# A change to a kernel

A Trainium2 kernel in raw Bass. Each change is traced through the code before it is run; then its result is given, and at the end why.

## The inputs

From the reference program:

~~~python
kernel_name = 'mk_gnn_preln_d4_gnn_r32_960b0e'
~~~

The reference program's inputs, by name, type and shape:

~~~text
x: float32 [3125, 64]
src: int32 [50000]
dst: int32 [50000]
edge_attr_32: float32 [50000, 32]
edge_type_16: int32 [50000]
edge_type_8: int32 [50000]
L0_gnn_weight: float32 [16, 64, 64]
L1_gnn_W_l: float32 [64, 64]
L1_gnn_b_l: float32 [64]
L1_gnn_W_r: float32 [64, 64]
L2_gnn_w1: float32 [160, 64]
L2_gnn_b1: float32 [64]
L2_gnn_w2: float32 [64, 64]
L2_gnn_b2: float32 [64]
L2_gnn_w3: float32 [128, 64]
L2_gnn_b3: float32 [64]
L2_gnn_w4: float32 [64, 64]
L2_gnn_b4: float32 [64]
L2_gnn_gamma: float32 [64]
L2_gnn_beta: float32 [64]
L3_gnn_rule_ids: int32 [4]
L3_gnn_W_r: float32 [8, 64, 64]
L3_gnn_Wq_w: float32 [64, 64]
L3_gnn_Wq_bias: float32 [64]
L3_gnn_Wk_w: float32 [192, 64]
L3_gnn_Wk_bias: float32 [64]
L3_gnn_rule_emb: float32 [32, 64]
L3_gnn_bias: float32 [64]
L3_gnn_ln_g: float32 [64]
L3_gnn_ln_b: float32 [64]
~~~

## The kernel

This version passes the check below. Parts that the changes do not touch are left out, as marked.

~~~python
import concourse.bass as bass
from concourse import mybir
from contextlib import ExitStack
P = 128
SG = 8
def network(nc, a, out, N, E):
    fp32, i32, bf16 = mybir.dt.float32, mybir.dt.int32, mybir.dt.bfloat16
    ALU, ACT = mybir.AluOpType, mybir.ActivationFunctionType
    AX = mybir.AxisListType.X
    PE_ = mybir.EngineType.PE
    SP_ = mybir.EngineType.SP
    DVE_, ACT_ = mybir.EngineType.DVE, mybir.EngineType.Activation
    D = a["x"].shape[1]
    ED = a["edge_attr_32"].shape[1]
    R0 = a["L0_gnn_weight"].shape[0]
    R3 = a["L3_gnn_W_r"].shape[0]
    NR = a["L3_gnn_rule_ids"].shape[0]
    TE = -(-E // P)
    TN = -(-N // P)
    SLOTS = -(-(TE + TN - 1) // (2 * SG)) * 2 * SG
    G = SLOTS // SG
    SC = -(-SLOTS // P)
    NT = TN + 1
    assert NT % 2 == 0 and SLOTS - (TE + TN - 1) <= 1 and G % 2 == 0
    M = NT // 2
    C = NT * D
# ... lines 27 to 30 left out
    with ctx:
# ... lines 32 to 41 left out
        table1_d = dram("table1", (NT * P, D))
# ... lines 43 to 47 left out
        W = D + 1
        PIECES = (16, 16, 12, 8)
# ... lines 50 to 52 left out
        flat = sb("flat", [P, SLOTS * D])
        values = flat[:, 0:2 * P * W].rearrange("p (s d) -> p s d", d=W)
        taken = [0]
        def early(rows_, shape, dt=fp32):
# ... lines 57 to 65 left out
                return x
# ... lines 67 to 72 stand in the diff
        iota_slot = sb("iota_slot", [P, SC])
# ... lines 74 to 79 left out
        w0 = early(P, [R0, D])
# ... lines 81 to 90 left out
        wr3 = sb("wr3", [P, R3, D])
# ... lines 92 to 101 left out
        rel_key = sb("rel_key", [P, R3, D])
        def row(name, t0=0, t1=NT):
# ... lines 104 to 116 left out
        tile_idx0 = early(P, [TE], i32)
        tile_idx1 = early(P, [TE], i32)
        tile_idx3 = sb("tile_idx3", [P, TE], i32)
# ... lines 120 to 124 left out
        uvT = sb("uvT", [P, 3 * C])
# ... lines 126 to 134 left out
        qn_room = sb("qn", [P, (NT - 1) * (D + NR) + P])
# ... lines 136 to 139 left out
        TG = -(-TE // SG)
        TRING = PLACES // SG
        got0 = got.rearrange("p (t d) -> p t d", d=W)
        assert TRING * SG >= TN + 4 * SG and PLACES * W >= 6 * SC * P and TE <= SC * P
        tile_pack = got[:, 0:3 * SC * P].bitcast(i32).rearrange("p (a c k) -> p a c k", a=3, c=SC)
        tile_work = got[:, 3 * SC * P:6 * SC * P].rearrange("p (a c k) -> p a c k", a=3, c=SC)
        oh = sb("oh", [P, 2, SG, P])
        drow = sb("drow", [P, 2, SG, P], bf16)
        ohT = sb("ohT", [P, 2, SG, P])
# ... lines 149 to 152 left out
        msg = sb("msg", [P, 2, SG, D])
        stage = early(P, [4, R0 * D])
        ea_rows = stage.rearrange("p b k -> p (b k)")
# ... lines 156 to 161 stand in the diff
        work = [early(P, [SC, P]) for _ in range(3)]
        drel_rows = early(P, [SC, P // 2]).bitcast(bf16)
        ps = ctx.enter_context(nc.psum_tensor("ps", [P, 4096], fp32))
        acc = ps[:, 0:2048]
        aux = ps[:, 2048:4096]
# ... lines 167 to 189 left out
        rescale = sb("rescale", [P, NT])
# ... lines 191 to 197 stand in the diff
        wqk = early(P, [2 * NR])
        bqk = early(P, [NR])
# ... lines 200 to 204 left out
        HALVES = ((0, 16), (16, NT))
        assert 8 < M <= 16 and M * P + 2 * NR * M <= 2048
        def pair(name):
            return paired[:, PAIRS.index(name), :]
        def part(x, t0, t1):
            return x[:, t0:t1, :]
# ... lines 211 to 228 left out
        room = [ps[:, 2048 + 512 * k:2048 + 512 * (k + 1)] for k in range(4)]
        def tiles(x):
            return x[:, 0:C].rearrange("p (t d) -> p t d", t=NT)
        S = {}
        def s(name):
            if name not in S:
                S[name] = sem(name)
            return S[name]
        for name in ("init", "const", "scratch", "x_in", "weights", "dst_in", "dve"):
            s(name)
        tile_gat = [s(f"tiles_gathered{b}") for b in range(TRING)]
# ... lines 240 to 254 left out
        def slot_places3(engine, g):
            return loaded(engine, slot_row[0:1, g, 2, :], (PLACES - 1) * 2 * D)
        def tiles_in(k):
            return min(SG, TE - k * SG)
# ... lines 259 to 270 stand in the diff
            for g in range(G):
# ... lines 272 to 293 left out
        for q in range(2):
            hf = slice(q * D, (q + 1) * D)
# ... lines 296 to 318 left out
        def _(sp):
# ... lines 320 to 324 left out
            sp.wait_ge(s("init"), INIT)
# ... lines 326 to 332 stand in the diff
            dflat = dst_d.rearrange("t k -> (t k)")
            sp.dma_start(dflat[1:E + 1].rearrange("(p k) -> p k", k=E // 16), a["dst"].rearrange("(p k) -> p k", k=E // 16)).then_inc(s("scratch"), 16)
            for j, name in enumerate(("src", "dst", "edge_type_16", "edge_type_8")):
                sp.dma_start(pack_d[0:TE - 1, j * P:(j + 1) * P], a[name][0:full].rearrange("(t k) -> t k", k=P)).then_inc(s("scratch"), 16)
                sp.dma_start(pack_d[TE - 1:TE, j * P:j * P + ELAST], a[name][full:E].unsqueeze(0)).then_inc(s("scratch"), 16)
            for j, f in enumerate((zero_i, fill_i, zero_i, zero_i)):
                sp.dma_start(pack_d[TE - 1:TE, j * P + ELAST:(j + 1) * P], f[0:1, 0:P - ELAST]).then_inc(s("scratch"), 16)
            for q in range(2):
                sp.dma_start(w0[q * D:(q + 1) * D], a["L0_gnn_weight"].rearrange("r i o -> i r o")).then_inc(s("w0_in"), 16)
            def table_out(l, n, b, table):
                sp.wait_ge(s("tabA"), NT * l + n + 1)
                sp.wait_ge(s("tabB"), NT * l + n + 1)
                sp.dma_start(table[bass.ds(n * P, P), :], stage[:, b, :]).then_inc(tab[b], 16)
# ... lines 346 to 351 stand in the diff
                sp.dma_start(d, w).then_inc(s("weights"), 16)
            sp.dma_start(ea_d[0:E, :].rearrange("(p k) d -> p (k d)", p=16), a["edge_attr_32"].rearrange("(p k) d -> p (k d)", p=16)).then_inc(s("ea_scratch"), 16)
            sp.dma_start(ea_d[E:TE * P, :].rearrange("n d -> (n d)").unsqueeze(0), zeros[0:1, :].unsqueeze(1).broadcast_to([1, (TE * P - E) * ED // 512, 512])).then_inc(s("ea_scratch"), 16)
# ... lines 355 to 357 left out
            sp.wait_ge(s("tile_work"), 1)
            sp.dma_start(src_d.rearrange("(c p) k -> p c k", p=P), src_rows).then_inc(s("src_out"), 16)
            sp.wait_ge(s("src_out"), 16)
            sp.wait_ge(s("drel_out"), 16 * SC)
# ... lines 362 to 371 stand in the diff
            sp.wait_ge(s("tables_made"), 1)
# ... lines 373 to 382 left out
            def drow_in(k, g, b):
                sp.wait_ge(s("ohT"), k * G + g + 1)
                sp.dma_start(drow[:, b], drel_d[bass.ds(g * SG, SG), :].rearrange("t k -> (t k)").unsqueeze(0).broadcast_to([P, SG * P])
                             .rearrange("p (s k) -> p s k", s=SG)).then_inc(drows[b], 16)
            sp.wait_ge(s("ea_slot_out"), 16 * SC)
# ... lines 388 to 393 stand in the diff
            sp.wait_ge(s("x_done"), 1)
            sp.dma_start(out[0:HALVES[0][1] * P, :].rearrange("(t p) d -> p t d", p=P), part(xs, *HALVES[0])).then_inc(s("stored"), 16)
            sp.wait_ge(s("x_done"), 2)
            sp.dma_start(out[HALVES[1][0] * P:(TN - 1) * P, :].rearrange("(t p) d -> p t d", p=P), xs[:, HALVES[1][0]:TN - 1, :]).then_inc(s("stored"), 16)
# ... lines 398 to 400 left out
        def _(pool):
            nc.gpsimd.iota(iota_n[:], pattern=[[1, P]], base=0, channel_multiplier=0, allow_small_or_imprecise_dtypes=True).then_inc(s("const"), 1)
# ... lines 403 to 407 left out
            nc.gpsimd.memset(ident[:], 0.0).then_inc(s("ident0"), 1)
# ... lines 409 to 413 left out
            pool.dma_start(dflat[0:1].unsqueeze(0), fill_i[0:1, 0:1]).then_inc(s("scratch_fill"), 16)
            pool.dma_start(dflat[E + 1:(TE + 1) * P].unsqueeze(0), fill_i[0:1, 0:(TE + 1) * P - E - 1]).then_inc(s("scratch_fill"), 16)
# ... lines 416 to 419 left out
            for c in range(SC):
                n = min(P, SLOTS - START[c])
                at_ = bass.IndirectOffsetOnAxis(ap=slot_ti[0:n, c:c + 1], axis=0)
# ... lines 423 to 433 stand in the diff
                if g >= TRING:
                    pool.wait_ge(s("used"), g - TRING + 3 + 3)
                gather_tiles(0, g, table0_d.rearrange("n (r d) -> (n r) d", d=D), lambda p: got0[:, p, 0:D], tile_idx0)
                if g in TAKE_EA:
# ... lines 438 to 441 left out
                    nc.gpsimd.indirect_dma_start(ea_rows[0:ROWS_OF[c], :], None, ea_d.rearrange("(t e) d -> t (e d)", e=P),
                                                 bass.IndirectOffsetOnAxis(ap=slot_ti[0:ROWS_OF[c], c:c + 1], axis=0)).then_inc(s("ea_taken"), 16)
# ... lines 444 to 466 stand in the diff
                gather_tiles(3, k, table3_d.rearrange("n (r d) -> (n r) d", d=2 * D), lambda p: got3[:, p, :], tile_idx3)
        @block.vector
        def _(dve):
            V = nc.vector
            chain = [0]
            def link(ins):
                chain[0] += 1
                ins.then_inc(s("dve"), 1)
                dve.wait_ge(s("dve"), chain[0])
# ... lines 476 to 508 left out
            def rectified():
                deviation()
                for t0, t1 in HALVES:
                    V.scalar_tensor_tensor(part(h, t0, t1), part(v, t0, t1), 0.0, each(std, t0, t1), ALU.max, ALU.mult).then_inc(s("h"), 1)
# ... lines 513 to 517 left out
            link(V.tensor_tensor(reach[:], reach_i[:], iota_tile[:], ALU.add))
# ... lines 519 to 524 stand in the diff
            dve.wait_ge(s("reach_row"), 1)
# ... lines 526 to 528 left out
            link(V.tensor_scalar(reach_i[:], slot_ti[:], PLACES - 1, None, ALU.bitwise_and))
# ... lines 530 to 541 stand in the diff
            V.tensor_copy(tile_work[:, 1], tile_pack[:, 0]).then_inc(s("tile_work"), 1)
            V.memset(qn_room[:, NT * QR:], 0.0)
# ... lines 544 to 557 left out
            for seg, other in ((seg_start, dprev), (seg_end, dnext)):
                link(V.tensor_tensor(seg[:], dst_, other, ALU.not_equal))
                link(V.tensor_tensor(seg[:], seg[:], valid[:], ALU.mult))
            for e, seg in enumerate((valid, seg_start)):
                link(V.scalar_tensor_tensor(masked, seg[:], -FAR, dst_, ALU.mult, ALU.add))
# ... lines 563 to 569 stand in the diff
                link(V.tensor_scalar(valid[:], valid[:], 2.0 * BIG, -BIG, ALU.mult, ALU.add))
                link(V.tensor_scalar(seg_start[:], seg_start[:], -BIG, None, ALU.mult))
                link(V.tensor_scalar(seg_end[:], seg_end[:], -BIG, None, ALU.mult))
# ... lines 573 to 579 left out
                link(V.tensor_scalar(aside[:, 1:2], slot_n[:, LAST:SC], float(PITCH), float(SHIFT), ALU.mult, ALU.add))
                link(V.tensor_tensor(aside[:, 1:2], aside[:, 1:2], aside[:, 0:1], ALU.subtract))
# ... lines 582 to 587 stand in the diff
                for e in range(2):
# ... lines 589 to 599 left out
            def onehots(g, b):
                for j in range(SG):
                    last = V.tensor_scalar(oh[:, b, j, :], iota_n[:], drel[:, bass.ds(g * SG + j, 1)], None, ALU.is_equal)
                last.then_inc(s("oh"), 1)
# ... lines 604 to 613 stand in the diff
                    m = TN // CH * q + c
# ... lines 615 to 621 left out
            def picked(q, b):
                dve.wait_ge(s("src_used"), BINS + TN // CH * (q + 1))
                first = ((q + 1) * 2 * SG + 2 * SG - PICK) % PLACES
                V.tensor_reduce(got0[:, first:first + PICK, 0:D], picked_ps[b].rearrange("p k a d -> p k d a"), AX, ALU.add).then_inc(s("picked"), 1)
# ... lines 626 to 637 left out
            dve.sem_inc(s("ohT"), 2)
# ... lines 639 to 645 left out
            def blocks(name, ps_):
                for q in range(2):
                    hf = slice(q * D, (q + 1) * D)
# ... lines 649 to 671 left out
            for q in range(2):
                hf = slice(q * D, (q + 1) * D)
# ... lines 674 to 681 left out
            for q in range(2):
                hf = slice(q * D, (q + 1) * D)
# ... lines 684 to 719 left out
                V.tensor_copy(part(u, t0, t1), part(tiles(acc), t0, t1)).then_inc(s("plain_table"), 1)
# ... lines 721 to 735 left out
            def step2(g, b, left):
# ... lines 737 to 741 left out
                place = slot_places(DVE_, g)
# ... lines 743 to 745 left out
            dve.sem_inc(s("edge_sum"), 1)
            before2(0, 0)
            groups(dve, step2)
            dve.wait_ge(s("used"), 2 + 3 * G)
            t0, t1 = HALVES[0]
            V.tensor_copy(part(u, t0, t1), part(tiles(acc), t0, t1)).then_inc(s("u"), 1)
            for k, (t0, t1) in enumerate(HALVES):
                dve.wait_ge(s("node_mm"), 13 + k)
                V.tensor_tensor(part(v, t0, t1), part(tiles(acc), t0, t1), part(pre2, t0, t1), ALU.add).then_inc(s("silu_in"), 1)
            for k, (t0, t1) in enumerate(HALVES):
                dve.wait_ge(s("node_mm"), 15 + k)
                V.tensor_tensor(part(v, t0, t1), part(tiles(acc), t0, t1), part(h, t0, t1), ALU.add).then_inc(s("centred"), 1)
            deviation(lambda: link(V.tensor_tensor(v, v, row("L2_gnn_gamma"), ALU.mult)))
            for t0, t1 in HALVES:
                link(V.tensor_tensor(part(v, t0, t1), part(v, t0, t1), each(std, t0, t1), ALU.mult))
# ... lines 761 to 766 stand in the diff
                V.tensor_tensor(stage[:, n % 4, :].rearrange("p (r q d) -> p r q d", q=2, d=D)[:, :, 1, :],
                                aux[:, n * D:(n + 1) * D].unsqueeze(1).broadcast_to([P, R3, D]), rel_key[:], ALU.add).then_inc(s("tabA"), 1)
            for k, (t0, t1) in enumerate(HALVES):
                dve.wait_ge(s("node_mm"), 19 + k)
# ... lines 771 to 783 stand in the diff
                V.tensor_copy(rule_e[:, lg * SG:(lg + 1) * SG, :].rearrange(both_halves, q=2), qr_ps[g % 2][:, :, :, D:QR])
# ... lines 785 to 788 left out
                V.tensor_reduce(base[:, g * SG:(g + 1) * SG], msg[:, 0], AX, ALU.add).then_inc(s("scored"), 1)
            def weights_of(w, b):
                dve.wait_ge(s("used"), 3 * G + w + 1)
                for j in range(SG):
                    last = V.tensor_scalar(oh[:, b % 2, j, :], iota_n[:], drel[:, bass.ds(w * SG + j, 1)], base[:, bass.ds(w * SG + j, 1)], ALU.is_equal, ALU.mult)
                last.then_inc(s("oh"), 1)
            def last_weights_of(k):
                w = FIRST[LAST] + k
                dve.wait_ge(s("used"), 3 * G + (w + 1 if k < 2 else FIRST[LAST] + 2 if k < 4 else w - 1))
                for j in range(SG):
                    last = V.tensor_scalar((oh, ohT)[k % 4 // 2][:, k % 2, j, :], iota_n[:], drel[:, bass.ds(w * SG + j, 1)], base[:, bass.ds(w * SG + j, 1)], ALU.is_equal, ALU.mult)
                last.then_inc(s("oh"), 1)
            def step3(c):
                def step(g, lg, b, left):
                    if left > 1:
                        before3(g + 1, (b + 1) % 2)
# ... lines 805 to 810 stand in the diff
                dve.wait_ge(s("sm_ps"), 4 * c + 1)
                link(V.tensor_tensor(top[0:n], room[0][0:n, 0:P], valid[0:n, c, :], ALU.min))
# ... lines 813 to 818 left out
                V.tensor_tensor_scan(carry_b[0:1, 0:n][:, ::-1], row_open[0:1, 1, c, 0:n][:, ::-1], room[2][0:1, 0:n][:, ::-1], -BIG, ALU.add, ALU.max).then_inc(s("sm"), 1)
# ... lines 820 to 824 left out
                dve.sem_inc(s("sm"), 1)
# ... lines 826 to 839 left out
                if c:
# ... lines 841 to 843 left out
                    dve.wait_ge(s("used"), 2 + 3 * G + FIRST[c])
# ... lines 845 to 847 left out
                dve.sem_inc(s("mixed"), 1)
            dve.sem_inc(s("scored"), 2)
# ... lines 850 to 855 stand in the diff
                last_weights_of(k)
            dve.wait_ge(s("used"), 2 + 4 * G)
            link(V.tensor_scalar(den[:], mixed[:, :, D], 1e-30, None, ALU.max))
            link(V.reciprocal(den[:], den[:]))
            for t0, t1 in HALVES:
                link(V.tensor_tensor(part(v, t0, t1), mixed[:, t0:t1, 0:D], each(den, t0, t1), ALU.mult))
                V.tensor_tensor(part(v, t0, t1), part(v, t0, t1), row("L3_gnn_bias", t0, t1), ALU.add).then_inc(s("centred"), 1)
            deviation(lambda: link(V.tensor_tensor(v, v, row("L3_gnn_ln_g"), ALU.mult)))
            for t0, t1 in HALVES:
                link(V.tensor_tensor(part(v, t0, t1), part(v, t0, t1), each(std, t0, t1), ALU.mult))
                link(V.tensor_tensor(part(v, t0, t1), part(v, t0, t1), row("L3_gnn_ln_b", t0, t1), ALU.add))
                V.scalar_tensor_tensor(part(xs, t0, t1), part(v, t0, t1), 0.0, part(xs, t0, t1), ALU.max, ALU.add).then_inc(s("x_done"), 1)
        @block.scalar
        def _(act):
            A = nc.scalar
# ... lines 871 to 879 left out
            def take_transposed(dest):
                for m in range(0, M, 4):
                    n = min(4, M - m)
                    act.wait_ge(s("T_ps"), moved[0] + 1)
                    A.copy(dest[:, m:m + n, :], tp[moved[0] % 2][:, 0:n * P].rearrange("p (m k) -> p m k", m=n)).then_inc(s("T_sb"), 1)
# ... lines 885 to 891 left out
            for n in range(NT):
# ... lines 893 to 896 left out
                if n >= EARLY:
                    act.wait_ge(s("tab_ps"), 2 * n + 1)
# ... lines 899 to 904 stand in the diff
# ... lines 905 to 938 left out
            act.wait_ge(s("used"), 2 + 3 * G)
            t0, t1 = HALVES[1]
            A.copy(part(u, t0, t1), part(tiles(acc), t0, t1)).then_inc(s("u_second"), 1)
            take_transposed(uT)
            for k, (t0, t1) in enumerate(HALVES):
                act.wait_ge(s("silu_in"), 1 + k)
                A.activation(part(u, t0, t1), part(v, t0, t1), ACT.Silu).then_inc(s("silu_out"), 1)
# ... lines 946 to 949 left out
            for n in range(NT):
                act.wait_ge(s("tab_ps"), 2 * NT + n + 1)
# ... lines 952 to 962 stand in the diff
                        to = padded_rows[:, lg * SG:(lg + 1) * SG, 0:D]
                    else:
                        to = values[:, START[c] % (2 * P) + lg * SG:START[c] % (2 * P) + (lg + 1) * SG, 0:D]
# ... lines 966 to 971 stand in the diff
                if c == LAST:
                    act.wait_ge(s("used"), 2 + 3 * G + FIRST[LAST - 1])
                    A.copy(flat[:, KEPT:KEPT + WIDE - W], zeros[:, 0:WIDE - W])
# ... lines 975 to 980 stand in the diff
                    A.activation(drop[:], drop[:], ACT.Exp, scale=float(D) ** -0.5).then_inc(s("drop"), 1)
                A.activation(prob[:, 0:n, :], prob[:, 0:n, :], ACT.Exp, scale=float(D) ** -0.5).then_inc(s("exp_out"), 1)
            root()
        @block.tensor
        def _(pe):
# ... lines 986 to 988 left out
            pe.sem_inc(s("used"), 2)
            pe.sem_inc(s("eaT_ps"), 2)
            pe.sem_inc(s("eb_ps"), 2)
            pe.sem_inc(s("qr_ps"), 2)
            pe.sem_inc(s("src_used"), BINS)
            pe.wait_ge(s("const"), 9)
            pe.wait_ge(s("reach"), 1)
# ... lines 996 to 1001 stand in the diff
# ... lines 1002 to 1018 left out
            def table_ps(l, n):
                hf = slice((n % 2) * D, (n % 2) * D + D)
# ... lines 1021 to 1031 left out
            def clear_sums():
                for c in range(4):
                    T.matmul(acc[:, 512 * c:512 * c + 512], zeros[:, 0:P], zeros[:], start=True, stop=True, skip_group_check=True)
# ... lines 1035 to 1050 left out
            def gathered_sums(l):
                pitch, shift, width = ((PITCH, SHIFT, W), (D, 0, D))[l]
# ... lines 1053 to 1061 stand in the diff
                            pe.wait_ge(s("picked"), 2 + g // 2)
                    for j in range(SG):
# ... lines 1064 to 1069 stand in the diff
            pe.wait_ge(s("w0_in"), 32)
# ... lines 1071 to 1084 left out
            pe.wait_ge(s("tile_work"), 1)
# ... lines 1086 to 1091 stand in the diff
            pe.wait_ge(s("tabA"), NT)
# ... lines 1093 to 1101 left out
            for e in range(2):
                T.transpose(aux[0:1, 1280 + P * e:1280 + P * (e + 1)], aside[:, e:e + 1], ident[:])
# ... lines 1104 to 1109 stand in the diff
            pe.wait_ge(s("T_sb"), moved[0])
# ... lines 1111 to 1184 left out
            pe.wait_ge(s("tabA"), 2 * NT)
# ... lines 1186 to 1191 stand in the diff
                for j in range(SG):
                    last = T.matmul(qr_ps[g % 2][:, j // 4, j % 4], ohT[:, b % 2, j, :], qn_room[:, bass.ds(n[j] * QR, P)], start=True, stop=True)
                last.then_inc(s("qr_ps"), 1)
            def weigh(w, lw, b, n=None):
                n = n or slot_tiles(PE_, w)
                pe.wait_ge(s("oh"), 3 * G + w + 1)
                pe.wait_ge(s("values"), w + 1)
# ... lines 1199 to 1201 left out
                last.then_inc(s("used"), 1)
            def step3(c):
                def step(g, lg, b, left):
# ... lines 1205 to 1210 stand in the diff
            def mix(c):
                n = ROWS_OF[c]
                pe.wait_ge(s("scored"), 2 + FIRST[c] + PIECES[c])
                T.transpose(room[0][0:n, 0:P], base[:, START[c]:START[c] + n], ident[:]).then_inc(s("sm_ps"), 1)
                pe.wait_ge(s("sm"), 3 * c + 1)
                T.transpose(room[1][0:1, 0:n], fore[0:n, P - 1:P], ident[0:n, 0:n])
                T.transpose(room[2][0:1, 0:n], back[0:n, 0:1], ident[0:n, 0:n]).then_inc(s("sm_ps"), 1)
                pe.wait_ge(s("sm"), 3 * c + 2)
                T.matmul(room[3][0:n, 0:1], carry_f[0:1, 0:n], ident[0:1, 0:1], start=True, stop=True)
                T.matmul(room[3][0:n, 1:2], carry_b[0:1, 1:n + 1], ident[0:1, 0:1], start=True, stop=True).then_inc(s("sm_ps"), 1)
                pe.wait_ge(s("sm"), 3 * c + 3)
                T.transpose(room[0][:, 0:n], top[0:n, :], ident[0:n, 0:n]).then_inc(s("sm_ps"), 1)
                if c:
# ... lines 1224 to 1232 stand in the diff
                w = FIRST[LAST] + k
                from_left = loaded(PE_, slot_aside[0:1, 0, k, :], ASIDE)
                at_ = loaded(PE_, slot_aside[0:1, 1, k, :], room_of(NT - 1))
                pe.wait_ge(s("oh"), 3 * G + w + 1)
                pe.wait_ge(s("values"), w + 1)
# ... lines 1238 to 1241 left out
                last.then_inc(s("used"), 1)
# ... lines 1243 to 1257 left out
~~~

## The check

Each version is built for the chip and then run in the instruction-level simulator with its race detector on. The run must end, and the outputs must be finite and agree with the reference within bounds. A version can fail by a data race, a semaphore race, a deadlock, NaN or inf, wrong values, a read of memory that it has not written, or a refusal by the build. The simulator fills memory that was never written with NaN and refuses most reads of bytes that still belong to an earlier tile.

## Change 1, to the kernel above

~~~diff
--- before.py
+++ after.py
@@ -67,6 +67,8 @@
             names = "abcd"[:len(shape)]
             return x.rearrange(f"p ({' '.join(names)}) -> p {' '.join(names)}", **dict(zip(names, shape)))
         PLACES = 64
+        WHOLE = (12, 16)
+        QR0 = D + NR
         got = early(P, [PLACES * W])
         ident = sb("ident", [P, P])
         iota_n = sb("iota_n", [P, P])
@@ -156,6 +158,13 @@
         assert P * ED == 4 * R0 * D
         base = sb("base", [P, SC * P])
         rule_e = sb("rule_e", [P, P, NR])
+        assert SG * WHOLE[0] <= P and 2 * WHOLE[0] * D <= NT * QR0 and 2 * WHOLE[0] * (R0 + 1) <= P * NR
+        ahead0 = qn_room[:, 0:2 * WHOLE[0] * D].rearrange("p (t d) -> p t d", d=D)
+        type0 = rule_e.rearrange("p s r -> p (s r)")[:, 0:2 * WHOLE[0] * R0].rearrange("p (t r) -> p t r", r=R0)
+        type0_i = rule_e.rearrange("p s r -> p (s r)")[:, 2 * WHOLE[0] * R0:2 * WHOLE[0] * (R0 + 1)].bitcast(i32).rearrange("p (k q) -> p k q", q=2)
+        sides = ohT.rearrange("p b j k -> p (b j k)").rearrange("p (q r d) -> p q r d", q=2, d=D)
+        aheadT0 = msg.rearrange("p b j d -> p (b j d)")[:, 0:2 * P].rearrange("p (b k) -> p b k", b=2)
+        assert 2 * R0 * D == 2 * SG * P
         pack = early(P, [SC, 4, P], i32)
         dprev = early(P, [SC, P], i32)
         dnext = early(P, [SC, P], i32)
@@ -191,7 +200,24 @@
         den = sb("den", [P, NT])
         prob = uvT[:, 0:P * NR].rearrange("p (s r) -> p s r", r=NR)
         prob_m = uvT[:, P * NR:2 * P * NR].rearrange("p (s r) -> p s r", r=NR)
+        assert WHOLE[1] <= PIECES[0] and 2 * WHOLE[1] <= 2 * P // R3 and 2 * P * NR + 2 * WHOLE[1] * D <= 2 * C
+        ahead3 = uvT[:, 2 * P * NR:2 * P * NR + 2 * WHOLE[1] * D].rearrange("p (t d) -> p t d", d=D)
+        oh_room = oh.rearrange("p b j k -> p (b j k)")
+        typeT = oh_room[:, 0:2 * P].rearrange("p (c k) -> p c k", c=2)
+        sides3 = oh_room[:, 256:256 + 2 * R3 * D].rearrange("p (q r d) -> p q r d", q=2, d=D)
+        type3_room = oh_room[:, 1280:1280 + 2 * P]
+        type3 = type3_room[:, 0:2 * WHOLE[1] * R3].rearrange("p (t r) -> p t r", r=R3)
+        aheadT3 = oh_room[:, 1536:1536 + 2 * P].rearrange("p (b k) -> p b k", b=2)
+        type3_i = oh_room[:, 1792:1792 + 2 * WHOLE[1]].bitcast(i32).rearrange("p (k q) -> p k q", q=2)
+        sel = oh_room[:, 1824:1832]
+        of_eight = oh_room[:, 1840:1856]
+        rel_one = oh_room[:, 1856:1856 + D]
+        h_room = h.rearrange("p t d -> p (t d)")
+        rel_rows = h_room[:, 0:16 * D].rearrange("p (c d) -> p c d", d=D)
+        wk1_both = h_room[:, 16 * D:16 * D + P]
+        assert R3 * 16 == P
         RING3 = 2 * P * W
+        got3 = flat[:, RING3:RING3 + PLACES * 2 * D].rearrange("p (t d) -> p t d", d=2 * D)
         assert RING3 + PLACES * 2 * D <= SLOTS * (D - 3) and 2 * P * NR <= C
         PAIRS = ("wk1", "w1a", "w1b", "w3a", "wq", "wl", "wr", "w23", "w4", "centre")
         paired = early(P, [len(PAIRS), P])
@@ -259,12 +285,14 @@
         PICKS = 22
         def picks_of(k):
             return PICK if k % 2 and 1 <= k // 2 <= PICKS else 0
+        def ahead_of(l, k):
+            return 2 if l in (0, 3) and k < WHOLE[l // 3] else 0
+        def fetched(l, k):
+            return tiles_in(k) - ahead_of(l, k) - (picks_of(k) if l == 1 else 0)
         def tiles_landed(eng, l, k):
             b = k % TRING
-            def gathered_in(n, q):
-                return tiles_in(q) - (picks_of(q) if n == 1 else 0)
-            of_layers = sum(gathered_in(n, q) for n in range(l) for q in range(b, TG, TRING))
-            eng.wait_ge(tile_gat[b], 16 * (of_layers + sum(gathered_in(l, q) for q in range(b, k + 1, TRING))))
+            of_layers = sum(fetched(n, q) for n in range(l) for q in range(b, TG, TRING))
+            eng.wait_ge(tile_gat[b], 16 * (of_layers + sum(fetched(l, q) for q in range(b, k + 1, TRING))))
         EARLY = 6
         TAKE_EA = (12, 22, 32, 42)
         def groups(eng, step):
@@ -326,7 +354,7 @@
             sp.dma_start(dst_rows[0:TE - 1 - (SC - 1) * P, SC - 1, :],
                          a["dst"][(SC - 1) * P * P:full].rearrange("(p k) -> p k", k=P)).then_inc(s("dst_in"), 16)
             for j, name in enumerate(("src", "edge_type_16", "edge_type_8")):
-                sp.dma_start(tile_pack[:, j, 0:SC - 1, :], a[name][0:(SC - 1) * P * P].rearrange("(c p k) -> p c k", p=P, k=P)).then_inc(s("tiles_in"), 16)
+                sp.dma_start(tile_pack[:, j, 0:SC - 1, :], a[name][0:(SC - 1) * P * P].rearrange("(c p k) -> p c k", p=P, k=P)).then_inc(s("tiles_in" if j else "sources_in"), 16)
                 sp.dma_start(tile_pack[0:TE - 1 - (SC - 1) * P, j, SC - 1, :],
                              a[name][(SC - 1) * P * P:full].rearrange("(p k) -> p k", k=P)).then_inc(s("tiles_in"), 16)
                 sp.dma_start(tile_pack[TE - 1 - (SC - 1) * P:TE - (SC - 1) * P, j, SC - 1, 0:ELAST], a[name][full:E].unsqueeze(0)).then_inc(s("tiles_in"), 16)
@@ -346,6 +374,11 @@
             def tables_out(l, table):
                 for n in range(NT):
                     table_out(l, n, n % 4, table)
+            def plain_table(src_, table, signal, count):
+                for k, (t0, t1) in enumerate(HALVES):
+                    sp.wait_ge(s(signal), count + k)
+                    sp.dma_start(table[t0 * P:t1 * P, :].rearrange("(t p) d -> p t d", p=P), part(src_, t0, t1)).then_inc(s("plain_table_out"), 16)
+            plain_table(h[:], table1_d, "h", 1)
             tables_out(0, table0_d)
             sp.wait_ge(s("init_w"), INIT_W)
             for d, w in WEIGHTS:
@@ -362,10 +395,6 @@
             for c in range(SC):
                 sp.wait_ge(s("ea_taken"), 16 * (c + 1))
                 sp.dma_start(ea_slot_d[START[c]:START[c] + ROWS_OF[c], :], ea_rows[0:ROWS_OF[c], :]).then_inc(s("ea_slot_out"), 16)
-            def plain_table(src_, table, signal, count):
-                for k, (t0, t1) in enumerate(HALVES):
-                    sp.wait_ge(s(signal), count + k)
-                    sp.dma_start(table[t0 * P:t1 * P, :].rearrange("(t p) d -> p t d", p=P), part(src_, t0, t1)).then_inc(s("plain_table_out"), 16)
             def src_in(q, b):
                 first = (q + 1) * 2 * SG + 2 * SG - PICK
                 sp.dma_start(src_row[:, b], src_d[first:first + PICK, :].rearrange("t k -> (t k)").unsqueeze(0).broadcast_to([P, PICK * P])).then_inc(srcs[b], 16)
@@ -388,6 +417,7 @@
             for g in range(G):
                 drow_in(0, g, g % 2)
                 ea_in(g, g % 2)
+            plain_table(h[:], table1_d, "h", 7)
             tables_out(1, table3_d)
             for g in range(G):
                 drow_in(1, g, g % 2)
@@ -423,11 +453,19 @@
                 nc.gpsimd.indirect_dma_start(pack[0:n, c, :, :].rearrange("p a k -> p (a k)"), None, pack_d[:, :], at_).then_inc(s("packed"), 16)
                 nc.gpsimd.indirect_dma_start(dprev[0:n, c, :], None, dst_d[:, :], at_).then_inc(s("packed"), 16)
                 nc.gpsimd.indirect_dma_start(dnext[0:n, c, :], None, dst_d[:, :], at_, element_offset=2).then_inc(s("packed"), 16)
+            def gather_ahead(l, rows_):
+                for i in range(2 * WHOLE[l // 3]):
+                    t = i // 2 * SG + SG - 2 + i % 2
+                    nc.gpsimd.indirect_dma_start(rows_[:, i, :], None, table1_d[:, :],
+                                                 bass.IndirectOffsetOnAxis(ap=tile_idx1[:, t:t + 1], axis=0)).then_inc(s("ahead_in"), 16)
+            pool.wait_ge(s("first_sources"), 1)
+            pool.wait_ge(s("plain_table_out"), 32)
+            gather_ahead(0, ahead0)
             pool.wait_ge(s("tables_made"), 1)
             for b in range(4):
                 pool.wait_ge(tab[b], 16 * len(range(b, NT, 4)))
             def gather_tiles(l, k, table, dest, idx):
-                for t in range(k * SG, k * SG + tiles_in(k) - (picks_of(k) if l == 1 else 0)):
+                for t in range(k * SG, k * SG + fetched(l, k)):
                     at_ = bass.IndirectOffsetOnAxis(ap=idx[:, t:t + 1], axis=0)
                     nc.gpsimd.indirect_dma_start(dest(t % PLACES), None, table, at_).then_inc(tile_gat[k % TRING], 16)
             for g in range(TG):
@@ -444,23 +482,25 @@
             pool.wait_ge(s("weights"), NW)
             nc.gpsimd.indirect_dma_start(rule_rows[:], None, a["L3_gnn_rule_emb"][:, :],
                                          bass.IndirectOffsetOnAxis(ap=rule_ids[:, 0:1], axis=0)).then_inc(s("rule_rows"), 16)
-            pool.wait_ge(s("plain_table_out"), 32)
+            pool.wait_ge(s("plain_table_out"), 64)
             for g in range(TG):
                 if g >= TRING:
                     pool.wait_ge(s("used"), G + g - TRING + 3 + 3)
                 gather_tiles(1, g, table1_d[:, :], lambda p: got0[:, p, 0:D], tile_idx1)
-            pool.wait_ge(s("plain_table_out"), 64)
+            pool.wait_ge(s("plain_table_out"), 96)
             for g in range(TG):
                 if g >= TRING:
                     pool.wait_ge(s("edge_sum"), g - TRING + 3 + 2)
                 gather_tiles(2, g, table2_d[:, :], lambda p: got0[:, p, 0:D], tile_idx1)
+            pool.wait_ge(s("plain_table_out"), 128)
+            gather_ahead(3, ahead3)
             for b in range(4):
                 pool.wait_ge(tab[b], 32 * len(range(b, NT, 4)))
-            got3 = flat[:, RING3:RING3 + PLACES * 2 * D].rearrange("p (t d) -> p t d", d=2 * D)
             for k in range(TG):
                 if k == 3:
                     pool.wait_ge(s("node_mm"), 20)
                     pool.wait_ge(s("qn"), 4)
+                    pool.wait_ge(s("key_parts"), 1)
                 if k >= TRING:
                     pool.wait_ge(s("scored"), k - TRING + 3 + 3)
                     pool.wait_ge(s("values"), k - TRING + 3 + 1)
@@ -519,6 +559,8 @@
             link(V.tensor_scalar(slot_t[:], iota_tile[:], float(TE - 1), 1e6, ALU.is_ge, ALU.mult))
             V.tensor_tensor(reach[:], reach[:], slot_t[:], ALU.add).then_inc(s("reach"), 1)
             centred(xs, *HALVES[1])
+            dve.wait_ge(s("sources_in"), 16)
+            V.tensor_copy(tile_work[:, 1, 0], tile_pack[:, 0, 0]).then_inc(s("first_rows"), 1)
             rectified()
             link(V.memset(pack[:, SC - 1, :, :], 0))
             dve.sem_inc(s("pack_clear"), 1)
@@ -530,12 +572,14 @@
             link(V.tensor_scalar(slot_place[:], reach_i[:], float(W), None, ALU.mult))
             link(V.tensor_tensor(slot_n[:], iota_slot[:], slot_t[:], ALU.subtract))
             V.tensor_scalar(slot_n128[:], slot_n[:], float(P), None, ALU.mult).then_inc(s("slot_t"), 1)
+            dve.wait_ge(s("first_ps"), 1)
+            V.tensor_copy(tile_idx1[:, 0:P], aux[:, 1536:1536 + P]).then_inc(s("first_sources"), 1)
             for n in range(EARLY):
                 table_half(n)
             dve.wait_ge(s("rows_ps"), 1)
             for k in range(2):
                 V.tensor_copy(slot_row[:, :, k, :], aux[0:1, 512 * k:512 * k + SLOTS].rearrange("o (g j) -> o g j", j=SG)).then_inc(s("n_row"), 1)
-            dve.wait_ge(s("tiles_in"), 16 * 9)
+            dve.wait_ge(s("tiles_in"), 16 * 8)
             link(V.scalar_tensor_tensor(tile_work[:, 0], tile_pack[:, 0], float(R0), tile_pack[:, 1], ALU.mult, ALU.add))
             link(V.scalar_tensor_tensor(tile_work[:, 2], tile_pack[:, 0], float(R3), tile_pack[:, 2], ALU.mult, ALU.add))
             link(V.tensor_copy(src_rows, tile_pack[:, 0]))
@@ -563,7 +607,8 @@
                 link(V.tensor_reduce(lows[:, e * SC:(e + 1) * SC], masked, AX, ALU.min))
             for j, (t, n) in enumerate(((tile_idx0, TE), (tile_idx1, TE), (tile_idx3[:], TE), (drel[:], SLOTS))):
                 dve.wait_ge(s("work_T"), j + 1)
-                link(V.tensor_copy(t, aux[:, 512 * j:512 * j + n]))
+                k = P if j == 1 else 0
+                link(V.tensor_copy(t[:, k:], aux[:, 512 * j + k:512 * j + n]))
             link(V.memset(got0[:, :, D:W], 1.0))
             dve.sem_inc(s("tables_made"), 1)
             def segment_bounds():
@@ -582,6 +627,9 @@
                 link(V.tensor_scalar(aside[:, 0:1], aside[:, 0:1], -1.0, float(ASIDE), ALU.mult, ALU.add))
                 link(V.tensor_scalar(slot_place[:], reach_i[:], float(2 * D), None, ALU.mult))
                 dve.sem_inc(s("bounds"), 1)
+                link(V.tensor_scalar(type0_i, tile_idx0[:, 0:SG * WHOLE[0]].rearrange("p (k j) -> p k j", j=SG)[:, :, SG - 2:SG], R0 - 1, None, ALU.bitwise_and))
+                link(V.tensor_tensor(type0, type0_i.rearrange("p k q -> p (k q)").unsqueeze(2).broadcast_to([P, 2 * WHOLE[0], R0]),
+                                     iota_n[:, 0:R0].unsqueeze(1).broadcast_to([P, 2 * WHOLE[0], R0]), ALU.is_equal))
                 dve.wait_ge(s("bounds_ps"), 1)
                 V.tensor_reduce(low_T[:], aux[0:2 * SC, 1024:1024 + P], AX, ALU.min).then_inc(s("bounds"), 1)
                 link(V.tensor_copy(row_open[:].rearrange("o e c k -> o (e c k)"), aux[0:1, 0:2 * SC * P]))
@@ -604,10 +652,27 @@
             def onehots_T(k, g, b):
                 dve.wait_ge(drows[b], (k * G // 2 + 1) * 16 + (g - b) * 8)
                 V.tensor_scalar(ohT[:, b], drow[:, b], iota_p[:, 0:1], None, ALU.is_equal).then_inc(s("ohT"), 1)
+            def of_type0(k):
+                place = (k * SG + SG - 2) % PLACES
+                dve.wait_ge(s("ahead_done"), k)
+                for half in range(2):
+                    dve.wait_ge(s("ahead_mm"), 2 * k + half + 1)
+                    for q in range(2):
+                        V.tensor_tensor(sides[:, q, R0 // 2 * half:R0 // 2 * (half + 1), :], room[2 * half + q].rearrange("p (r d) -> p r d", d=D),
+                                        type0[:, 2 * k + q, R0 // 2 * half:R0 // 2 * (half + 1)].unsqueeze(2).broadcast_to([P, R0 // 2, D]),
+                                        ALU.mult).then_inc(s("ahead_read"), 1)
+                dve.wait_ge(s("ahead_read"), 4 * k + 5)
+                if k >= TRING:
+                    dve.wait_ge(s("used"), k - TRING + 3 + 3)
+                V.tensor_reduce(got0[:, place:place + 2, 0:D], sides.rearrange("p q r d -> p q d r"), AX, ALU.add).then_inc(s("ahead_done"), 1)
             def first_layer():
+                dve.sem_inc(s("ahead_read"), 1)
+                of_type0(0)
                 for g in range(G):
                     dve.wait_ge(s("used"), g + 1)
                     onehots(g, g % 2)
+                    if g + 1 < WHOLE[0]:
+                        of_type0(g + 1)
             def sources(q, b):
                 dve.wait_ge(srcs[b], 8 * (q - b) + 16)
                 for c in range(TN // CH):
@@ -761,6 +826,15 @@
                 link(V.tensor_tensor(part(xs, t0, t1), part(xs, t0, t1), part(v, t0, t1), ALU.add))
                 centred(xs, t0, t1)
             rectified()
+            link(V.tensor_reduce(sel, ident.rearrange("p (i r) -> p r i", r=R3), AX, ALU.add))
+            link(V.tensor_reduce(of_eight, ident.rearrange("p (c r) -> p c r", r=R3), AX, ALU.add))
+            link(V.tensor_tensor(sides3[:, 0], rel_key[:], sel.unsqueeze(2).broadcast_to([P, R3, D]), ALU.mult))
+            link(V.tensor_reduce(rel_one, sides3[:, 0].rearrange("p r d -> p d r"), AX, ALU.add))
+            if 2 * WHOLE[1] * R3 < 2 * P:
+                link(V.memset(type3_room[:, 2 * WHOLE[1] * R3:], 0.0))
+            link(V.tensor_scalar(type3_i, tile_idx3[:, 0:SG * WHOLE[1]].rearrange("p (k j) -> p k j", j=SG)[:, :, SG - 2:SG], R3 - 1, None, ALU.bitwise_and))
+            V.tensor_tensor(type3, type3_i.rearrange("p k q -> p (k q)").unsqueeze(2).broadcast_to([P, 2 * WHOLE[1], R3]),
+                            iota_n[:, 0:R3].unsqueeze(1).broadcast_to([P, 2 * WHOLE[1], R3]), ALU.is_equal).then_inc(s("types"), 1)
             for n in range(NT):
                 dve.wait_ge(s("node_mm"), 17 + (n >= HALVES[1][0]))
                 stage_free(dve, 1, n)
@@ -771,13 +845,30 @@
                 V.tensor_tensor(qn[:, t0:t1, 0:D], part(tiles(aux), t0, t1), row("L3_gnn_Wq_bias", t0, t1), ALU.add).then_inc(s("qn"), 1)
             V.tensor_tensor(qn[:, :, D:QR], aux[:, M * P:M * P + NT * NR].rearrange("p (t r) -> p t r", r=NR),
                             bqk.unsqueeze(1).broadcast_to([P, NT, NR]), ALU.add).then_inc(s("qn"), 1)
+            dve.wait_ge(s("plain_table_out"), 128)
+            V.tensor_copy(wk1_both, pair("wk1")).then_inc(s("key_parts"), 1)
+            V.tensor_tensor(rel_rows, rel_one.unsqueeze(1).broadcast_to([P, 16, D]), of_eight.unsqueeze(2).broadcast_to([P, 16, D]), ALU.mult).then_inc(s("key_parts"), 1)
             def before3(g, b):
                 dve.wait_ge(s("qr_ps"), g + 1)
                 onehots_T(1, g, b)
+            def of_type3(k):
+                place = (k * SG + SG - 2) % PLACES
+                dve.wait_ge(s("ahead_done"), 12 + k)
+                dve.wait_ge(s("ahead_mm"), 24 + k + 1)
+                for q in range(2):
+                    V.tensor_tensor(sides3[:, q], acc[:, 512 * q:512 * q + 512].rearrange("p (r d) -> p r d", d=D),
+                                    type3[:, 2 * k + q].unsqueeze(2).broadcast_to([P, R3, D]), ALU.mult).then_inc(s("ahead_read"), 1)
+                dve.wait_ge(s("ahead_read"), 49 + 2 * k + 2)
+                if k >= TRING:
+                    dve.wait_ge(s("scored"), k - TRING + 3 + 3)
+                    dve.wait_ge(s("values"), k - TRING + 3 + 1)
+                V.tensor_reduce(got3[:, place:place + 2, 0:D], sides3.rearrange("p q r d -> p q d r"), AX, ALU.add).then_inc(s("ahead_done"), 1)
             def score(g, lg, b):
                 place = slot_places3(DVE_, g)
                 if g < TG:
                     tiles_landed(dve, 3, g)
+                if g < WHOLE[1]:
+                    dve.wait_ge(s("ahead_keys"), g + 1)
                 dve.wait_ge(s("scored"), g + 2)
                 dve.wait_ge(s("qr_ps"), g + 3)
                 both_halves = "p (q s) d -> p q s d"
@@ -805,6 +896,8 @@
                     for k, w in enumerate(summed(c, lg, left)):
                         weights_of(w, half_of(c, lg, b, left, k))
                     score(g, lg, b)
+                    if g + 1 < WHOLE[1]:
+                        of_type3(g + 1)
                 return step
             def mix(c):
                 n = ROWS_OF[c]
@@ -850,6 +943,8 @@
             dve.sem_inc(s("prod"), 2)
             for c in range(SC):
                 before3(FIRST[c], 0)
+                if c == 0:
+                    of_type3(0)
                 chunk(dve, c, step3(c))
                 mix(c)
             for k in range(1, PIECES[LAST]):
@@ -899,6 +994,11 @@
                     A.copy(stage[:, n % 4, 0:512], acc[:, at_:at_ + 512]).then_inc(s("tabA"), 1)
                 act.wait_ge(s("tab_ps"), 2 * n + 2)
                 A.copy(stage[:, n % 4, 512:1024], acc[:, at_ + 512:at_ + 1024]).then_inc(s("tabB"), 1)
+            for k in range(WHOLE[0]):
+                act.wait_ge(s("ahead_T"), k + 1)
+                if k >= 2:
+                    act.wait_ge(s("ahead_mm"), 2 * (k - 1))
+                A.copy(aheadT0[:, k % 2], room[0][:, 0:P]).then_inc(s("ahead_sb"), 1)
             root()
             take_transposed(hT)
             act.wait_ge(s("qn"), 1)
@@ -952,11 +1052,24 @@
                 stage_free(1, n)
                 A.copy(stage[:, n % 4, :].rearrange("p (r q d) -> p r q d", q=2, d=D)[:, :, 0, :],
                        acc[:, (n % 4) * 512:(n % 4) * 512 + 512].rearrange("p (r d) -> p r d", d=D)).then_inc(s("tabB"), 1)
+            def turned3(k):
+                act.wait_ge(s("ahead_T"), 12 + k + 1)
+                if k >= 2:
+                    act.wait_ge(s("ahead_mm"), 24 + k - 1)
+                A.copy(aheadT3[:, k % 2], acc[:, 1536:1536 + P]).then_inc(s("ahead_sb"), 1)
+            def keys3(k):
+                place = (k * SG + SG - 2) % PLACES
+                act.wait_ge(s("ahead_mm"), 24 + k + 1)
+                if k >= TRING:
+                    act.wait_ge(s("scored"), k - TRING + 3 + 3)
+                A.copy(got3[:, place:place + 2, D:2 * D], acc[:, 1024:1024 + 2 * D].rearrange("p (q d) -> p q d", q=2)).then_inc(s("ahead_keys"), 1)
             def step3(c):
                 def step(g, lg, b, left):
                     place = slot_places3(ACT_, g)
                     if g < TG:
                         tiles_landed(act, 3, g)
+                    if g < WHOLE[1]:
+                        act.wait_ge(s("ahead_done"), 12 + g + 1)
                     if c == 2:
                         act.wait_ge(s("used"), 3 * G + g - 2 * PIECES[0] + 3)
                     if c == LAST:
@@ -966,6 +1079,10 @@
                     for j in range(SG):
                         last = A.copy(to[:, j, :], flat[:, bass.ds(place[j] + RING3, D)])
                     last.then_inc(s("values"), 1)
+                    if g + 1 < WHOLE[1]:
+                        keys3(g + 1)
+                    if g + 2 < WHOLE[1]:
+                        turned3(g + 2)
                 return step
             for c in range(SC):
                 n = ROWS_OF[c]
@@ -975,6 +1092,12 @@
                     for lg in range(PIECES[LAST]):
                         A.copy(padded_rows[:, lg * SG:(lg + 1) * SG, W:WIDE], zeros[:, 0:SG * (WIDE - W)].rearrange("p (s d) -> p s d", s=SG))
                     A.activation(padded_rows[:, :, D:W], zeros[:, 0:ROWS_OF[LAST]].unsqueeze(2), ACT.Copy, bias=1.0).then_inc(s("padding"), 1)
+                if c == 0:
+                    act.wait_ge(s("typeT_ps"), 1)
+                    A.copy(typeT, acc[:, 1536:1536 + 2 * P].rearrange("p (c k) -> p c k", c=2)).then_inc(s("typeT_sb"), 1)
+                    turned3(0)
+                    keys3(0)
+                    turned3(1)
                 chunk(act, c, step3(c))
                 act.wait_ge(s("exp_in"), c + 1)
                 if c:
@@ -996,6 +1119,8 @@
             for c in range(SC):
                 last = T.matmul(aux[:, 1024 + c * P:1024 + (c + 1) * P], reach[:, c:c + 1].broadcast_to([P, P]), ident[:], start=True, stop=True)
             last.then_inc(s("reach_row"), 1)
+            pe.wait_ge(s("first_rows"), 1)
+            T.transpose(aux[:, 1536:1536 + P], tile_work[:, 1, 0], ident[:]).then_inc(s("first_ps"), 1)
             def node_transposes(src, *ready):
                 for m in range(0, M, 4):
                     if m in (0, HALVES[1][0] // 2):
@@ -1053,9 +1178,13 @@
                 def step(g, b, left):
                     if l == 1 and g % 2 == 0 and g // 2 < PICKS:
                         pick(g // 2, g // 2 % 2)
+                    if l == 0 and g + 1 < WHOLE[0]:
+                        typed0(g + 1)
                     n = slot_tiles(PE_, g)
                     place = slot_places(PE_, g)
                     pe.wait_ge(s("oh"), l * G + g + 1)
+                    if l == 0:
+                        pe.wait_ge(s("ahead_done"), min(g + 1, WHOLE[0]))
                     if g < TG:
                         tiles_landed(pe, l, g)
                         if l == 1 and picks_of(g):
@@ -1064,6 +1193,8 @@
                         last = T.matmul(acc[:, bass.ds(n[j] * pitch + shift, width)], oh[:, b % 2, j, :], got[:, bass.ds(place[j], width)],
                                         start=False, stop=True, skip_group_check=True)
                     last.then_inc(s("used"), 1)
+                    if l == 0 and g + 2 < WHOLE[0]:
+                        turned0(g + 2)
                 groups(pe, step)
             node_transposes(h[:], *both("h", 1))
             pe.wait_ge(s("T_sb"), moved[0])
@@ -1086,6 +1217,7 @@
             for j in range(3):
                 rows_to_columns(j, tile_work[:, j], [c * P for c in range(SC)])
             pe.wait_ge(s("work"), 1)
+            pe.wait_ge(s("first_sources"), 1)
             rows_to_columns(3, work[2], START)
             for n in range(LATE, NT):
                 table_ps(0, n)
@@ -1104,6 +1236,23 @@
             T.transpose(aux[0:2 * SC, 1024:1024 + P], lows[:], ident[:]).then_inc(s("bounds_ps"), 1)
             pe.wait_ge(s("bounds"), 2)
             T.matmul(aux[:, 1536:1536 + 2 * SC], low_T[:].broadcast_to([2 * SC, P]), ident[0:2 * SC, 0:2 * SC], start=True, stop=True).then_inc(s("bounds_ps"), 1)
+            def turned0(k):
+                pe.wait_ge(s("ahead_read"), 1 if k == 0 else 4 * k - 2)
+                T.transpose(room[0][:, 0:P], ahead0[:, 2 * k:2 * k + 2, :].rearrange("p t d -> p (t d)"), ident[:]).then_inc(s("ahead_T"), 1)
+            def typed0(k):
+                pe.wait_ge(s("ahead_sb"), k + 1)
+                for half in range(2):
+                    if k:
+                        pe.wait_ge(s("ahead_read"), 4 * k - 1 + 2 * half)
+                    for q in range(2):
+                        hf = slice(q * D, (q + 1) * D)
+                        last = T.matmul(room[2 * half + q], aheadT0[hf, k % 2, :], w0[hf].rearrange("p r d -> p (r d)")[:, 512 * half:512 * half + 512],
+                                        start=True, stop=True)
+                    last.then_inc(s("ahead_mm"), 1)
+            pe.wait_ge(s("ahead_in"), 16 * 2 * WHOLE[0])
+            turned0(0)
+            typed0(0)
+            turned0(1)
             gathered_sums(0)
             node_transposes(h[:], *both("h", 3))
             clear_sums()
@@ -1186,6 +1335,24 @@
             node_products(aux, hT, pair("wq"), more=wqk)
             pe.wait_ge(s("tabB"), 2 * NT)
             pe.wait_ge(s("qn"), 4)
+            pe.wait_ge(s("types"), 1)
+            for c in range(2):
+                last = T.transpose(acc[:, 1536 + c * P:1536 + (c + 1) * P], type3_room[:, c * P:(c + 1) * P], ident[:])
+            last.then_inc(s("typeT_ps"), 1)
+            def turned3(k):
+                T.transpose(acc[:, 1536:1536 + P], ahead3[:, 2 * k:2 * k + 2, :].rearrange("p t d -> p (t d)"), ident[:]).then_inc(s("ahead_T"), 1)
+            def typed3(k):
+                pe.wait_ge(s("ahead_sb"), 12 + k + 1)
+                if k:
+                    pe.wait_ge(s("ahead_read"), 49 + 2 * k)
+                    pe.wait_ge(s("ahead_keys"), k)
+                for q in range(2):
+                    hf = slice(q * D, (q + 1) * D)
+                    T.matmul(acc[:, 512 * q:512 * q + 512], aheadT3[hf, k % 2, :], wr3[hf].rearrange("p r d -> p (r d)"), start=True, stop=True)
+                T.matmul(acc[:, 1024:1024 + P], aheadT3[:, k % 2, :], wk1_both, start=True, stop=False, skip_group_check=True)
+                last = T.matmul(acc[:, 1024:1024 + P], typeT[:, k // 8, :], rel_rows[:, 2 * (k % 8):2 * (k % 8) + 2, :].rearrange("p q d -> p (q d)"),
+                                start=False, stop=True, skip_group_check=True)
+                last.then_inc(s("ahead_mm"), 1)
             def query(g, b, n):
                 pe.wait_ge(s("ohT"), G + g + 3)
                 pe.wait_ge(s("prod"), g + 1)
@@ -1205,6 +1372,10 @@
                     n = slot_tiles(PE_, g)
                     earlier = [(w, slot_tiles(PE_, w)) for w in summed(c, lg, left)]
                     query(g, b, n)
+                    if g + 1 < WHOLE[1]:
+                        typed3(g + 1)
+                    if g + 2 < WHOLE[1]:
+                        turned3(g + 2)
                     for k, (w, n_w) in enumerate(earlier):
                         weigh(w, w if c < 3 else w - 2 * PIECES[0], half_of(c, lg, b, left, k), n_w)
                 return step
@@ -1224,9 +1395,18 @@
                     pe.wait_ge(s("drop"), c)
                     T.matmul(room[1][:, 0:1], drop[:].broadcast_to([1, P]), ident[0:1, 0:1], start=True, stop=True).then_inc(s("drop_ps"), 1)
                 pe.wait_ge(s("mixed"), c + 1)
-            clear_sums()
+            pe.wait_ge(s("typeT_sb"), 1)
+            pe.wait_ge(s("key_parts"), 2)
+            pe.wait_ge(s("ahead_in"), 16 * 56)
+            turned3(0)
+            typed3(0)
+            turned3(1)
             for c in range(SC):
                 chunk(pe, c, step3(c))
+                if c == 0:
+                    pe.wait_ge(s("ahead_read"), 81)
+                    pe.wait_ge(s("ahead_keys"), WHOLE[1])
+                    clear_sums()
                 mix(c)
             pe.wait_ge(s("padding"), 1)
             for k in range(PIECES[LAST]):
~~~

### Trace

1. Inventory, in diff order.
- Setup: `WHOLE = (12, 16)` and `QR0`. Layer 0 views: `ahead0` (qn_room), `type0`/`type0_i` (rule_e), `sides` (ohT), `aheadT0` (msg).
- Layer 3 views: `ahead3` (uvT), typeT/sides3/type3/aheadT3/type3_i/sel/of_eight/rel_one (oh), rel_rows and `wk1_both` (h). `got3` moves up.
- `ahead_of`, `fetched`, `tiles_landed`: tile_gat counts.
- SP: `sources_in` split from `tiles_in`; plain_table moved earlier; table1_d written again from h at counts 1 and 7.
- Pool: `gather_ahead` on `ahead_in`; plain_table_out thresholds 32/64/96/128; `key_parts` wait at k == 3.
- DVE: first_rows, first_sources, tiles_in 16*8, partial tile_idx1 copy, type0, of_type0, type3 and rel rows, of_type3, score wait.
- ACT: layer 0 turning loop, turned3, keys3, typeT copy.
- PE: first_ps, turned0/typed0, typeT transposes, turned3/typed3, `clear_sums` moved behind chunk 0.

2. Sizes. The asserts and views give D=64, R0=16, R3=8. M=15 and NR=4 fit `M * P + 2 * NR * M <= 2048` (1920+120). NT=30, G=52, SLOTS=416, SC=4, W=65 and TRING=8.
- ahead0: 1536 of 2040, below the memset at NT*QR.
- type0 plus type0_i: 384+24=408 of 512.
- sides: 2048, all of ohT. aheadT0: 256 of 1024.
- oh_room: 0-256, 256-1280, 1280-1536, 1536-1792, 1792-1824, 1824-1832, 1840-1856, 1856-1920. Disjoint, within 2048.
- ahead3: 1024..3072, under 2C=3840 and clear of prob/prob_m at 0..1024.
- h_room: 1152 of 1920. Everything fits.

3. Early indices. tile_pack[:, 0, 0] is waited with `sources_in` 16, its only increment. The nine tiles_in increments become eight and the wait is 16*8. The transpose of tile_work[:, 1, 0] gives [edge, tile], as tile_idx1 needs. Largest ahead tiles are 11*8+7=95 and 15*8+7=127, both under 128. The later overwrite of tile_work[:, 1] follows `dve.wait_ge(s("first_ps"), 1)`. Bank 3 is rewritten by rows_to_columns(3) only after `first_sources`. Could node_transposes write that bank sooner? The place of `tp` is left out, so this cannot be settled.

4. table1_d. The first write waits for h 1 and 2. Pool waits 32 and gathers 24 tiles; PE waits 16*24=384. The layer 1 rewrite depends on h after layer 0, which depends on that PE wait. Thresholds 64, 96 and 128 follow the order of the plain tables, two DMAs each. `ahead_in` ends at 16*(24+32)=896=16*56. The hidden plain_table and rectified calls decide that 7 is the right h count; four rectifications of two give 7 and 8.

5. Layer 0 PSUM ring. ahead_read starts at 1 and gains 4 per k.
- k=0: turned0(0) waits 1; ACT copies; typed0(0) writes rooms 0,1 then 2,3. DVE waits ahead_mm 1 and 2, reads, waits ahead_read 5, reduces.
- k=1: turned0(1) rewrites room 0 and waits 4-2=2, the first DVE read of k=0. typed0(1) waits 3, then 5, so both rooms are read each time.
- k=6: turned0 waits 22=1+20+1; typed0 waits 23 and 25. Right.
- k=11: typed0 waits 43 and 45; the final count is 49.
- aheadT0 reuse waits ahead_mm 2(k-1), the end of typed0(k-2).
The two row tiles q=0 and q=1 write different banks, which keeps to the rule on the Trainium skill's PSUM page that different row tiles cannot access the same PSUM bank at the same time.

6. Layer 0 progress. PE step g: typed0(g+1) needs ahead_read up to 4g+5, supplied by of_type0(g), which needs only typed0(g) and used. DVE onehots(g) waits used g+1, i.e. groups through g-2. turned0(g+2) waits 4g+6, the first read of of_type0(g+1); DVE reaches it after onehots(g) without needing PE's current group. No cycle. For k=8 the ring write waits used 6, groups 0..3, the same bound pool uses for g=8. PE reads behind ahead_done min(g+1, 12).

7. Gather counts. fetched gives 6 for k<12 in layer 0 and k<16 in layer 3. gather_tiles and tiles_landed use the same function, so counts agree, and places 6 and 7 of those groups are left to the compute engines.

8. Arithmetic of layer 3. sel is (p%8==r), of_eight is (p//8==c), so rel_one[p]=rel_key[p%8]. typeT rows are (t%16, r). With k//8 and 2(k%8)+q the product picks rel_key of the edge's type. aheadT3 times wk1_both gives both keys if pair("wk1") is block diagonal, as a pair used on two-tile transposes implies. start=True then start=False on one bank accumulates. Values land in 0:D and keys in D:2D, matching stage's q=0 and q=1. Each DVE product has one PSUM input. RAW pairs are linked or waited.

9. Layer 3 ring. Bases are ahead_T 12, ahead_sb 12, ahead_done 12, ahead_mm 24, ahead_read 49.
- k=0: PE waits typeT_sb before turned3(0) overwrites bank 3; ACT reaches ahead_sb 13; typed3(0) gives ahead_mm 25; DVE then waits 51.
- k=1: typed3 waits ahead_sb 14, ahead_read 51, ahead_keys 1.
- k=8: of_type3 waits scored 6 and values 4; keys3 waits scored 6. The old readers are groups 0..3.
- k=15: ahead_read reaches 81 and ahead_keys 16, which clear_sums waits for. ahead_sb 28 was awaited by typed3(15), so bank 3 is read.
PE step g runs query(g) then typed3(g+1), which needs of_type3(g), behind DVE's score(g-1). It does not need query(g+1), so nothing closes a cycle.

10. Buffer reuse. Are the oh views still wanted when weights_of writes oh? Chunk 0 has 16 groups = WHOLE[1], and of_type3(15) waits ahead_mm 40, so PE is finished with typeT and aheadT3. h_room: DVE waits plain_table_out 128 and has passed node_mm 20, so both readers of h are done. uvT regions 0 and 1: h 7 follows layer 2's products; hT's place is not printed, and the 2*C assert leaves the third region free.

11. flat reuse. tile_idx1 sits in the early area and gather_ahead(3) reads it. ACT's first values write follows ahead_T 13, behind ahead_in 896. Pool's first got3 writes do not wait for ahead_in, and they cover flat 16640..19712. tile_idx1 is allocated after got (4160) and w0 (1024), far below unless hidden buffers are large. of_type3(0) writes flat 17408..17664 and does not wait for the tab DMAs that read `stage`. Stage's offset depends on hidden early() calls; a conflict is possible but no printed line shows it. wk1's copy is guarded at k == 3 by `key_parts`.

12. Weighing. Every printed counter agrees on first, middle and last trips, and no printed line gives a fault. The residual risk is an unordered access through hidden addresses: of_type3(0) against stage, or tp against bank 3. The riskiest new access, typed0 over rooms read by DVE, is closed by `pe.wait_ge(s("ahead_read"), 4 * k - 1 + 2 * half)`. The forecast is a pass, with a data race as the main alternative.

Verdict before the run: it passes the check (chance of passing: 69 in 100).

### Result

The version passed the check. It also gave the right result on a Trainium2 chip.

## Why change 1 passed

A near version failed with a data race:

~~~text
RaceCondition: Single-core race (core 0)
WRITE(flat) without proper synchronization with prior op READ(flat) which is DVE instruction #2389, but this WRITE is only synchronized with DVE instructions through #2388. The current op is SDMA packets on SWDGE queue 0 (qPoolDynamic) engines 0,1,2,3,4,5,6,7,8,9,10,11,12,13,14,15 (#1156 on engine 0).
Prior Instruction I-11537 : DVE TensorCopy wait:S[plain_table_out]>=128 out=[dt.float32@h_set+1024:[[1664, 128], [1, 128]]] in=[dt.float32@flat_set+19984:[[26624, 128], [1, 128]]]  update:S[key_parts]++1
[cut]
~~~

From that version to this one:

~~~diff
--- before.py
+++ after.py
@@ -501,4 +501,5 @@
                     pool.wait_ge(s("node_mm"), 20)
                     pool.wait_ge(s("qn"), 4)
+                    pool.wait_ge(s("key_parts"), 1)
                 if k >= TRING:
                     pool.wait_ge(s("scored"), k - TRING + 3 + 3)
~~~

The weak point is the new late reader of `pair("wk1")`. DVE runs `V.tensor_copy(wk1_both, pair("wk1")).then_inc(s("key_parts"), 1)` only after qn is complete, when Pool may already be filling `got3`, whose later places share `flat` bytes with `pair("wk1")`.

The message gives that read as `flat_set+19984`, 128 elements, so 19984..20112. `got3` starts at RING3 = 2*128*65 = 16640, with 128 elements per place. The read therefore touches places 26 and 27. Groups 0 to 2 fetch up to place 21 and end at 19456. Group 3 fetches places 24..29, which are 19712..20480, so k == 3 is the first gather that meets it.

`pool.wait_ge(s("qn"), 4)` covers only DVE's work up to qn. The near version lacks `pool.wait_ge(s("key_parts"), 1)`. Its SWDGE write was synchronized through DVE #2388, likely the last qn add, while the copy is #2389. The message does not print the write's address; the k == 3 gather into place 26 is the likely one.

The added wait puts the copy's completion before that write. The rule comes from the message and code: a wait on an earlier DVE instruction does not cover a later one.

The trace in hindsight. The forecast was right. Step 11 named the deciding guard, `key_parts` at k == 3, without the address; step 12 ranked another access as riskiest.

Step 2: "NT=30", "M=15", "1920+120", "1152 of 1920" and "2C=3840" are false. The message gives `h` a row of 1664, so NT=26, M=13 and 2C=3328. With NR=4, as the trace took it, the sum is 1664+104=1768, and "1536 of 2040" is 1536 of 1768. Everything still fits.

Step 11: "cover flat 16640..19712" is false; fetches for k 0 to 2 end at 19456.

The doubts about `tp`'s bank, `stage` against of_type3(0), and hidden early buffers rested on left-out lines. The clean run settles them for the race detector. The h count of 7 was inferred from a hidden call.

To carry over. When a change adds a late read of a buffer that a ring will overwrite, compute the first ring group that reaches its bytes and check that the writer's wait covers that read, since a wait on an earlier instruction of the same engine does not.
